# Two pairs finished on the Pool engine, and one pair's feed-forward stage moved from step 6 to step 7

A Trainium2 kernel in raw Bass, reviewed for correctness before it was run.

## The reference

~~~python
import numpy as np
import jax
import jax.numpy as jnp
def _softmax(x, axis=-1):
    return jax.nn.softmax(x, axis=axis)
def _gelu(x):
    return jax.nn.gelu(x, approximate=True)
def _silu(x):
    return jax.nn.silu(x)
def _sigmoid(x):
    return jax.nn.sigmoid(x)
def _layernorm(x, axis=-1, eps=1e-05):
    m = jnp.mean(x, axis=axis, keepdims=True)
    v = jnp.var(x, axis=axis, keepdims=True)
    return (x - m) / jnp.sqrt(v + eps)
def _scatter_add(tgt, idx, src, axis=0):
    return tgt.at[idx].add(src)
def _segment_sum(src, seg, n):
    return jax.ops.segment_sum(src, seg, n)
kernel_name = 'mk_flamingo_gated_d1_seqx_r4_bf30a1'
def setup_inputs(seed: int=0):
    np.random.seed(seed)
    _w = jnp.asarray
    def _rec_inputs():
        import jax
        import jax.numpy as jnp
        _rk = jax.random.key(seed)
        x = -0.0003929 + 0.9999 * jax.random.normal(jax.random.fold_in(_rk, 1), (16, 128, 256), jnp.float32)
        _lenS = 128 - jax.random.randint(jax.random.fold_in(_rk, 7), (16,), 0, max(1, 128 // 4) + 1, jnp.int32)
        _lenS2 = 128 - jax.random.randint(jax.random.fold_in(_rk, 8), (16,), 0, max(1, 128 // 4) + 1, jnp.int32)
        _ctx_1024P = jax.random.normal(jax.random.fold_in(_rk, 11), (16, 16, 256), jnp.float32)
        _ctx_1024c = jax.random.dirichlet(jax.random.fold_in(_rk, 511), 0.3 * jnp.ones((16,), jnp.float32), (16, 128))
        _ctx_1024t = jnp.einsum('bsk,bkd->bsd', _ctx_1024c, _ctx_1024P)
        _ctx_1024t = _ctx_1024t * jax.lax.rsqrt(jnp.mean(jnp.square(_ctx_1024t)) + 1e-12) * 0.953939
        ctx_1024 = 2.81802e-05 + 1.00001 * (_ctx_1024t + 0.3 * jax.random.normal(jax.random.fold_in(_rk, 611), (16, 128, 256), jnp.float32))
        _g = jax.random.normal(jax.random.fold_in(_rk, 9001), (2, 1), jnp.float32)
        _g = jnp.sign(_g) * jnp.maximum(jnp.abs(_g), 1.0) + (_g == 0) * 1.0
        g_xattn = _g[0]
        g_ffn = _g[1]
        return (x, ctx_1024, g_xattn, g_ffn)
    x, ctx_1024, g_xattn, g_ffn = _rec_inputs()
    def _L0_xattn_setup():
        import jax, jax.numpy as jnp
        import numpy as np
        WINDOW_SIZE = 20
        NEG_BIG = -100000000.0
        def band_mask(S):
            idx = jnp.arange(S)
            return jnp.where(jnp.abs(idx[:, None] - idx[None, :]) <= WINDOW_SIZE, 0.0, NEG_BIG).astype(jnp.float32)
        key = jax.random.key(seed)
        k1, k2, k3, k4 = jax.random.split(key, 4)
        B, S, Dq, Dk = (8, 512, 256, 256)
        queries = jax.random.normal(k1, (B, S, Dq), dtype=jnp.float32)
        keys = jax.random.normal(k2, (B, S, Dk), dtype=jnp.float32)
        lim = 1.0 / np.sqrt(Dk)
        W_reduce = jax.random.uniform(k3, (Dq, Dk), jnp.float32, -lim, lim)
        b_reduce = jax.random.uniform(k4, (Dq,), jnp.float32, -lim, lim)
        return {'queries': queries, 'keys': keys, 'W_reduce': W_reduce, 'b_reduce': b_reduce}
    _L0_xattn_all = _L0_xattn_setup()
    _L0_xattn_in = {k: v for k, v in _L0_xattn_all.items() if k in ('W_reduce', 'b_reduce')}
    del _L0_xattn_all
    def _L0_ffn_setup():
        import jax, jax.numpy as jnp
        import numpy as np
        FEATURES = 256
        D_IN = 256
        def fp8_gemm_optimized(x, input_scale, kernel, kernel_scale):
            s_in = input_scale[0]
            s_k = kernel_scale[0]
            x_q = (x.astype(jnp.float32) / s_in).astype(jnp.float8_e4m3fn)
            k_q = (kernel.astype(jnp.float32) / s_k).astype(jnp.float8_e4m3fn)
            y = jnp.dot(x_q.astype(jnp.float32), k_q.astype(jnp.float32), preferred_element_type=jnp.float32)
            return y * (s_in * s_k)
        key = jax.random.key(seed)
        kx, kk, kb = jax.random.split(key, 3)
        x = jax.random.normal(kx, (4, 2048, D_IN), dtype=jnp.float32)
        limit = np.sqrt(6.0 / (D_IN + FEATURES)).astype(np.float32)
        kernel = jax.random.uniform(kk, (D_IN, FEATURES), dtype=jnp.float32, minval=-limit, maxval=limit).astype(jnp.bfloat16)
        input_scale = jnp.ones((1,), dtype=jnp.float32)
        kernel_scale = jnp.ones((1,), dtype=jnp.float32)
        bias = jnp.zeros((FEATURES,), dtype=jnp.bfloat16)
        return {'x': x, 'kernel': kernel, 'input_scale': input_scale, 'kernel_scale': kernel_scale, 'bias': bias}
    _L0_ffn_all = _L0_ffn_setup()
    _L0_ffn_in = {k: v for k, v in _L0_ffn_all.items() if k in ('kernel', 'input_scale', 'kernel_scale', 'bias')}
    del _L0_ffn_all
    return {'x': x, 'ctx_1024': ctx_1024, 'g_xattn': g_xattn, 'g_ffn': g_ffn, 'L0_xattn_W_reduce': _L0_xattn_in['W_reduce'], 'L0_xattn_b_reduce': _L0_xattn_in['b_reduce'], 'L0_ffn_kernel': _L0_ffn_in['kernel'], 'L0_ffn_input_scale': _L0_ffn_in['input_scale'], 'L0_ffn_kernel_scale': _L0_ffn_in['kernel_scale'], 'L0_ffn_bias': _L0_ffn_in['bias']}
def reference(x, ctx_1024, g_xattn, g_ffn, L0_xattn_W_reduce, L0_xattn_b_reduce, L0_ffn_kernel, L0_ffn_input_scale, L0_ffn_kernel_scale, L0_ffn_bias):
    import jax
    import jax.numpy as jnp
    def _L0_xattn_ref(queries, keys, W_reduce, b_reduce):
        import jax, jax.numpy as jnp
        import numpy as np
        WINDOW_SIZE = 20
        NEG_BIG = -100000000.0
        def band_mask(S):
            idx = jnp.arange(S)
            return jnp.where(jnp.abs(idx[:, None] - idx[None, :]) <= WINDOW_SIZE, 0.0, NEG_BIG).astype(jnp.float32)
        values = keys
        keys_r = jnp.einsum('bkd,qd->bkq', keys, W_reduce) + b_reduce
        sims = jnp.einsum('bqd,bkd->bqk', queries, keys_r)
        sims = sims + band_mask(queries.shape[1])
        weights = jax.nn.softmax(sims, axis=-1)
        return jnp.einsum('bqk,bkd->bqd', weights, values)
    def _L0_ffn_ref(x, kernel, input_scale, kernel_scale, bias):
        import jax, jax.numpy as jnp
        import numpy as np
        FEATURES = 256
        D_IN = 256
        def fp8_gemm_optimized(x, input_scale, kernel, kernel_scale):
            s_in = input_scale[0]
            s_k = kernel_scale[0]
            x_q = (x.astype(jnp.float32) / s_in).astype(jnp.float8_e4m3fn)
            k_q = (kernel.astype(jnp.float32) / s_k).astype(jnp.float8_e4m3fn)
            y = jnp.dot(x_q.astype(jnp.float32), k_q.astype(jnp.float32), preferred_element_type=jnp.float32)
            return y * (s_in * s_k)
        dtype = jnp.bfloat16
        x = x.astype(dtype)
        orig_shape = x.shape
        x2 = x.reshape(-1, x.shape[-1])
        y = fp8_gemm_optimized(x2, input_scale, kernel, kernel_scale)
        y = y.astype(dtype) + bias
        return y.reshape(orig_shape[:-1] + (FEATURES,))
    x = x + jnp.tanh(g_xattn[0]) * _L0_xattn_ref(_layernorm(x, axis=-1), ctx_1024, L0_xattn_W_reduce, L0_xattn_b_reduce)
    x = x + jnp.tanh(g_ffn[0]) * _L0_ffn_ref(_layernorm(x, axis=-1), L0_ffn_kernel, L0_ffn_input_scale, L0_ffn_kernel_scale, L0_ffn_bias)
    return x
_drawn_inputs = setup_inputs
def setup_inputs(seed=0):
    import zlib
    import numpy as np
    out = dict(_drawn_inputs(seed))
    spreads = {'L0_ffn_bias': (0.0, 0.1)}
    factors = {}
    for name, (base, spread) in spreads.items():
        noise = np.random.default_rng([zlib.crc32(name.encode()), seed]).standard_normal(out[name].shape)
        drawn = base * np.exp(spread * noise) if base else spread * noise
        out[name] = jnp.asarray(drawn.astype(out[name].dtype))
    for name, factor in factors.items():
        out[name] = (out[name] * factor).astype(out[name].dtype)
    return out
~~~

## The kernel before

This version passed the check below.

~~~python
from contextlib import ExitStack
import concourse.bass as bass
from concourse import mybir
F32 = mybir.dt.float32
BF16 = mybir.dt.bfloat16
FP8 = mybir.dt.float8e4
I32 = mybir.dt.int32
ALU = mybir.AluOpType
ACT = mybir.ActivationFunctionType
P = 128
WINDOW = 20
EPS = 1e-5
OUTSIDE = 1e30
ROUND_4_BITS = 1.5 * 2.0 ** 20
E4M3_LEAST_NORMAL = 2.0 ** -6
E4M3_LARGEST_FINITE = 3.4e38 / 464
CHIP_E4M3_LARGEST = 240.0
WARM_UP = 8
def flamingo_block(nc, x, x_t, ctx, ctx_t, w_t, small, ffn_consts, out):
    D = 256
    DC = D // P
    PAIR = 2 * D
    PAIRS = x.shape[1] // PAIR
    NB = 2
    LAST = PAIRS - 1
    ASIDE = LAST - 2
    assert x.shape[0] == P and PAIRS >= 8 and PAIRS % 2 == 0
    with ExitStack() as stack:
        def sb(name, shape, dt=F32):
            return stack.enter_context(nc.sbuf_tensor(name, shape, dt))
        def bank(name, shape, dt=F32):
            return stack.enter_context(nc.psum_tensor(name, shape, dt))
        def sem(name):
            return stack.enter_context(nc.semaphore(name))
        x_sb = sb("x_sb", [P, PAIRS * PAIR])
        ctx_sb = sb("ctx_sb", [P, PAIRS * PAIR])
        ctxt_sb = sb("ctxt_sb", [P, PAIRS * PAIR])
        xt_sb = sb("xt_sb", [P, 2, DC, NB, P])
        keys_sb = sb("keys_sb", [P, 2, DC, NB, P])
        neg_sb = sb("neg_sb", [P, 2, NB, P])
        probs_sb = sb("probs_sb", [P, 2, NB, P])
        probst_sb = sb("probst_sb", [P, 2, NB, P])
        normed_sb = sb("normed_sb", [P, 2, NB, DC, P], BF16)
        quant_sb = sb("quant_sb", [P, 2, NB, DC, P], FP8)
        scaled_sb = sb("scaled_sb", [P, NB, DC * P])
        wide_sb = sb("wide_sb", [P, 2, NB, DC, P], BF16)
        y_sb = sb("y_sb", [P, 2, NB, D], BF16)
        gated_sb = sb("gated_sb", [P, NB * D])
        negmin_sb = sb("negmin_sb", [P, 2, NB])
        rowsum_sb = sb("rowsum_sb", [P, 2, NB])
        recip_sb = sb("recip_sb", [P, 2, NB])
        bn1_sb = sb("bn1_sb", [P, 2, NB, 6])
        mv1_sb = sb("mv1_sb", [P, 2, NB, 2])
        var1_sb = sb("var1_sb", [P, 2, NB])
        rstd1_sb = sb("rstd1_sb", [P, 2, NB])
        bn2_sb = sb("bn2_sb", [P, 2, NB, 6])
        mv2_sb = sb("mv2_sb", [P, 2, NB, 2])
        var2_sb = sb("var2_sb", [P, 2, NB])
        negmean2_sb = sb("negmean2_sb", [P, 2, NB])
        rstd2_sb = sb("rstd2_sb", [P, 2, NB])
        w_sb = sb("w_sb", [P, DC, D])
        wc_sb = sb("wc_sb", [P, DC, D])
        wstat_sb = sb("wstat_sb", [P, DC + 1, 6])
        wmean_sb = sb("wmean_sb", [P, DC + 1, 2])
        small_sb = sb("small_sb", [P, 4 + DC + D])
        scal_sb = small_sb[:, 0:4]
        bcol_sb = small_sb[:, 4:4 + DC]
        brow_sb = small_sb[:, 4 + DC:4 + DC + D]
        bc_sb = sb("bc_sb", [P, DC])
        ffnc_sb = sb("ffnc_sb", [P, (DC + NB) * D], BF16)
        wf_sb = ffnc_sb[:, 0:DC * D]
        bias_sb = ffnc_sb[:, DC * D:(DC + NB) * D].rearrange("p (b f) -> p b f", b=NB)
        wq_sb = sb("wq_sb", [P, DC, D], BF16)
        tanh_sb = sb("tanh_sb", [P, 2])
        inv_sb = sb("inv_sb", [P, 2])
        prod_sb = sb("prod_sb", [P, 1])
        half_sb = sb("half_sb", [P, NB])
        band_sb = sb("band_sb", [P, P])
        ident_sb = sb("ident_sb", [P, P])
        identb_sb = sb("identb_sb", [P, P], BF16)
        is_wide_sb = sb("is_wide_sb", [P, 1], I32)
        wscaled_sb = sb("wscaled_sb", [P, DC * D])
        magic_sb = sb("magic_sb", [P, DC * D])
        rounded_sb = sb("rounded_sb", [P, DC * D], BF16)
        spoil_sb = sb("spoil_sb", [P, DC * D], BF16)
        warm_sb = sb("warm_sb", [P, PAIR], BF16)
        keys_ps = bank("keys_ps", [P, DC, NB * P])
        scores_ps = [bank(f"scores_ps{h}", [P, 512]) for h in range(NB)]
        probst_ps = bank("probst_ps", [P, 4, P])
        attn_ps = [bank(f"attn_ps{h}", [P, 512]) for h in range(NB)]
        normedt_ps = bank("normedt_ps", [P, 2 * NB, DC, P], BF16)
        ffn_ps = bank("ffn_ps", [P, NB, D])
        def normedt_at(p, h):
            if p == LAST and h == 1:
                return scores_ps[1][:, 0:P].bitcast(BF16).rearrange("p (c r) -> p c r", c=DC)
            return normedt_ps[:, h]
        def keys_at(p, o):
            return ffn_ps[:, 0] if p == 0 and o == 1 else keys_ps[:, o, :]
        def ffn_at(p, h):
            return (attn_ps[0], scores_ps[0])[h][:, 0:D] if p == LAST else ffn_ps[:, h, :]
        x_landed = [sem("x_landed0"), sem("x_landed1")]
        xt_landed = [sem("xt_landed0"), sem("xt_landed1")]
        ctx_landed = [sem("ctx_landed0"), sem("ctx_landed1")]
        ctxt_landed = [sem("ctxt_landed0"), sem("ctxt_landed1")]
        w_landed = [sem("w_landed0"), sem("w_landed1")]
        small_landed = sem("small_landed")
        ffn_landed = sem("ffn_landed")
        stored = sem("stored")
        pool_step = sem("pool_step")
        consts_made = sem("consts_made")
        tanh_made = sem("tanh_made")
        scales_made = sem("scales_made")
        wstats_done = sem("wstats_done")
        wmeans_done = sem("wmeans_done")
        w_centred = sem("w_centred")
        b_centred = sem("b_centred")
        zeros_made = sem("zeros_made")
        wide_decided = sem("wide_decided")
        magic_made = sem("magic_made")
        weights_rounded = sem("weights_rounded")
        dve_step = sem("dve_step")
        wq_made = sem("wq_made")
        keys_done = sem("keys_done")
        first_keys_copied = sem("first_keys_copied")
        keys_copied = sem("keys_copied")
        scores_done = sem("scores_done")
        masked = sem("masked")
        probs_done = sem("probs_done")
        probst_done = sem("probst_done")
        probst_copied = sem("probst_copied")
        attn_done = sem("attn_done")
        recip_done = sem("recip_done")
        resid_done = sem("resid_done")
        bn1_done = sem("bn1_done")
        stats1_done = sem("stats1_done")
        var1_done = sem("var1_done")
        rstd1_done = sem("rstd1_done")
        bn2_done = sem("bn2_done")
        stats2_done = sem("stats2_done")
        var2_done = sem("var2_done")
        rstd2_done = sem("rstd2_done")
        var2_last = sem("var2_last")
        normed = sem("normed")
        normedt_done = sem("normedt_done")
        quantized = sem("quantized")
        scaled_done = sem("scaled_done")
        ffn_done = sem("ffn_done")
        y_copied = sem("y_copied")
        y_biased = sem("y_biased")
        result_done = sem("result_done")
        aside_done = sem("aside_done")
        block = stack.enter_context(nc.Block())
        def landed_count(p, parity):
            return (p - parity) * 8 + 16
        def take_magic(link, u, magic):
            link(nc.vector.tensor_scalar(magic.bitcast(I32), u.bitcast(I32), 0x7F800000, None, ALU.bitwise_and))
            return nc.vector.tensor_scalar(magic, magic, E4M3_LEAST_NORMAL, ROUND_4_BITS, ALU.max, ALU.mult)
        def spoil_overflows(link, rounded, zeros_or_nan, out_e4m3):
            link(nc.vector.tensor_scalar(zeros_or_nan, rounded, E4M3_LARGEST_FINITE, 0.0, ALU.mult, ALU.mult))
            return nc.vector.tensor_tensor(out_e4m3, rounded, zeros_or_nan, ALU.add)
        def branch(engine, program):
            engine.wait_ge(wide_decided, 1)
            is_wide = engine.value_load(is_wide_sb[0:1, 0:1], min_val=0, max_val=1)
            with engine.If(is_wide == 0):
                program(False)
            with engine.Else():
                program(True)
        def cols(p, start, size):
            return bass.ds(p * PAIR + start, size)
        @block.sync
        def _(sp):
            def load(p, parity, first=False):
                for dst, src, landed in ((ctxt_sb, ctx_t, ctxt_landed), (x_sb, x, x_landed), (ctx_sb, ctx, ctx_landed)):
                    if not first:
                        sp.wait_ge(landed[parity], landed_count(p - 2, parity))
                    sp.dma_start(dst[:, cols(p, 0, PAIR)], src[:, cols(p, 0, PAIR)]).then_inc(landed[parity], 16)
                    if dst is x_sb and first and p == 0:
                        sp.dma_start(ffnc_sb[:, :], ffn_consts).then_inc(ffn_landed, 16)
                    if dst is ctxt_sb:
                        if first and p == 0:
                            sp.dma_start(small_sb[:, :], small).then_inc(small_landed, 16)
                        if not first:
                            sp.wait_ge(scores_done, (p - 2) * NB + NB)
                        sp.dma_start(xt_sb[:, parity].rearrange("p c b r -> p (c b r)"),
                                     x_t[:, cols(p, 0, PAIR)]).then_inc(xt_landed[parity], 16)
            def store(p):
                if p == ASIDE:
                    sp.wait_ge(aside_done, 2)
                else:
                    sp.wait_ge(result_done, p * NB + (NB if p < ASIDE else 0))
                sp.dma_start(out[:, cols(p, 0, PAIR)], x_sb[:, cols(p, 0, PAIR)]).then_inc(stored, 16)
            def store_last(h):
                sp.wait_ge(result_done, (LAST - 1) * NB + h + 1)
                sp.dma_start(out[:, cols(LAST, h * D, D)], x_sb[:, cols(LAST, h * D, D)]).then_inc(stored, 16)
            def step(i, parity):
                if i + 2 < PAIRS:
                    load(i + 2, parity)
                if i >= 3:
                    store(i - 3)
            for c in range(DC):
                sp.dma_start(w_sb[:, c, :], w_t[:, c * D:(c + 1) * D]).then_inc(w_landed[c], 16)
            load(0, 0, first=True)
            load(1, 1, first=True)
            for i in range(PAIRS):
                step(i, i % 2)
            store(LAST - 1)
            store(ASIDE)
            for h in range(NB):
                store_last(h)
            sp.wait_ge(stored, 16 * (LAST + NB))
        @block.gpsimd
        def _(pool):
            made = [0]
            def link(ins):
                made[0] += 1
                ins.then_inc(pool_step, 1)
                pool.wait_ge(pool_step, made[0])
            link(nc.gpsimd.memset(ident_sb[:, :], 0.0))
            link(nc.gpsimd.affine_select(out=ident_sb[:, :], in_=ident_sb[:, :], compare_op=ALU.not_equal, fill=1.0,
                                         base=0, pattern=[[-1, P]], channel_multiplier=1))
            link(nc.gpsimd.memset(half_sb[:, :], -0.5))
            link(nc.gpsimd.memset(band_sb[:, :], 0.0))
            link(nc.gpsimd.affine_select(out=band_sb[:, :], in_=band_sb[:, :], compare_op=ALU.is_ge, fill=OUTSIDE,
                                         base=WINDOW, pattern=[[-1, P]], channel_multiplier=1))
            link(nc.gpsimd.affine_select(out=band_sb[:, :], in_=band_sb[:, :], compare_op=ALU.is_ge, fill=OUTSIDE,
                                         base=WINDOW, pattern=[[1, P]], channel_multiplier=-1))
            nc.gpsimd.tensor_copy(identb_sb[:, :], ident_sb[:, :]).then_inc(consts_made, 1)
            def rstd1(p, s):
                pool.wait_ge(stats1_done, p * NB + NB)
                nc.gpsimd.tensor_scalar(var1_sb[:, s, :], mv1_sb[:, s, :, 1], 1.0, EPS,
                                        ALU.mult, ALU.add).then_inc(var1_done, 1)
                pool.wait_ge(var1_done, p + 1)
                nc.gpsimd.tensor_tensor(rstd1_sb[:, s, :], var1_sb[:, s, :], half_sb[:, :],
                                        ALU.pow).then_inc(rstd1_done, 1)
            def norm2(p, s):
                pool.wait_ge(stats2_done, p * NB + NB)
                nc.gpsimd.tensor_scalar(var2_sb[:, s, :], mv2_sb[:, s, :, 1], 1.0, EPS,
                                        ALU.mult, ALU.add).then_inc(var2_done, 1)
                nc.gpsimd.tensor_scalar(negmean2_sb[:, s, :], mv2_sb[:, s, :, 0], -1.0, 0.0,
                                        ALU.mult, ALU.add).then_inc(var2_done, 1)
                pool.wait_ge(var2_done, p * 2 + 2)
                nc.gpsimd.tensor_tensor(rstd2_sb[:, s, :], var2_sb[:, s, :], half_sb[:, :],
                                        ALU.pow).then_inc(rstd2_done, 1)
                pool.wait_ge(rstd2_done, p + 1)
                for h in range(NB):
                    nc.gpsimd.tensor_scalar(normed_sb[:, s, h].rearrange("p c r -> p (c r)"), x_sb[:, cols(p, h * D, D)],
                                            negmean2_sb[:, s, h:h + 1], rstd2_sb[:, s, h:h + 1],
                                            ALU.add, ALU.mult).then_inc(normed, 1)
            def step(i, parity):
                if i + 1 < PAIRS:
                    rstd1(i + 1, 1 - parity)
                if i >= 1:
                    norm2(i - 1, 1 - parity)
            pool.wait_ge(small_landed, 16)
            nc.gpsimd.tensor_scalar(is_wide_sb[:, :], scal_sb[:, 2:3], scal_sb[:, 2:3], D / CHIP_E4M3_LARGEST ** 2,
                                    ALU.mult, ALU.is_lt).then_inc(wide_decided, 1)
            def round_weights():
                pool.wait_ge(magic_made, 1)
                nc.gpsimd.tensor_tensor(wscaled_sb[:, :], wscaled_sb[:, :], magic_sb[:, :],
                                        ALU.add).then_inc(weights_rounded, 1)
                pool.wait_ge(weights_rounded, 1)
                nc.gpsimd.tensor_tensor(rounded_sb[:, :], wscaled_sb[:, :], magic_sb[:, :],
                                        ALU.subtract).then_inc(weights_rounded, 1)
            rstd1(0, 0)
            round_weights()
            for i in range(PAIRS):
                step(i, i % 2)
            for h in range(NB):
                pool.wait_ge(var2_last, h + 1)
                nc.gpsimd.tensor_tensor(rstd2_sb[:, LAST % 2, h:h + 1], var2_sb[:, LAST % 2, h:h + 1], half_sb[:, 0:1],
                                        ALU.pow).then_inc(rstd2_done, 1)
            pool.wait_ge(y_biased, ASIDE + 1)
            nc.gpsimd.tensor_scalar(gated_sb[:, :], y_sb[:, ASIDE % 2].rearrange("p b f -> p (b f)"),
                                    tanh_sb[:, 1:2], 0.0, ALU.mult, ALU.add).then_inc(aside_done, 1)
            pool.wait_ge(aside_done, 1)
            xs = x_sb[:, cols(ASIDE, 0, PAIR)]
            nc.gpsimd.tensor_tensor(xs, xs, gated_sb[:, :], ALU.add).then_inc(aside_done, 1)
        @block.scalar
        def _(act):
            nc.scalar.preload_act_table(ACT.Exp)
            act.wait_ge(small_landed, 16)
            nc.scalar.activation(tanh_sb[:, :], scal_sb[:, 0:2], ACT.Tanh).then_inc(tanh_made, 1)
            def copy_keys(p, s):
                for c in range(DC):
                    act.wait_ge(keys_done, p + DC if p != 0 else c + 1)
                    ins = nc.scalar.activation(keys_sb[:, s, c].rearrange("p b k -> p (b k)"), keys_at(p, c),
                                               ACT.Identity, bias=bc_sb[:, c:c + 1])
                    if p == 0:
                        ins.then_inc(first_keys_copied, 1)
                if p > 0:
                    ins.then_inc(keys_copied, 1)
            def softmax(p, s):
                for h in range(NB):
                    act.wait_ge(masked, p * NB + h + 1)
                    nc.scalar.activation(probs_sb[:, s, h], neg_sb[:, s, h], ACT.Exp, bias=negmin_sb[:, s, h:h + 1],
                                         scale=-1.0, accum_out=rowsum_sb[:, s, h:h + 1]).then_inc(probs_done, 1)
            def copy_probst(p, s):
                act.wait_ge(probst_done, p + 1)
                if p == 0:
                    act.wait_ge(tanh_made, 1)
                nc.scalar.activation(probst_sb[:, s], probst_ps[:, 0:NB, :], ACT.Copy,
                                     scale=tanh_sb[:, 0:1]).then_inc(probst_copied, 1)
            def scale_wide(p, h):
                nc.scalar.activation(scaled_sb[:, h], normedt_at(p, h).rearrange("p c r -> p (c r)"), ACT.Copy,
                                     scale=inv_sb[:, 0:1]).then_inc(scaled_done, 1)
            def quantize(p, s, wide):
                act.wait_ge(normedt_done, p + 1)
                if p == 0:
                    act.wait_ge(scales_made, 2)
                if wide:
                    for h in range(NB):
                        scale_wide(p, h)
                    return
                nc.scalar.activation(quant_sb[:, s].rearrange("p b c r -> p (b c r)"),
                                     normedt_ps[:, 0:NB].rearrange("p b c r -> p (b c r)"), ACT.Copy,
                                     scale=inv_sb[:, 0:1], saturate=False).then_inc(quantized, 1)
            def copy_y(p, s):
                act.wait_ge(ffn_done, p + 1)
                if p >= 2:
                    act.wait_ge(result_done, (p - 1) * NB)
                nc.scalar.activation(y_sb[:, s], ffn_ps[:, :, :], ACT.Copy, scale=prod_sb[:, 0:1]).then_inc(y_copied, 1)
            def quantize_last(h, wide):
                act.wait_ge(normedt_done, LAST + h + 1)
                if wide:
                    scale_wide(LAST, h)
                    return
                nc.scalar.activation(quant_sb[:, LAST % 2, h], normedt_at(LAST, h), ACT.Copy,
                                     scale=inv_sb[:, 0:1], saturate=False).then_inc(quantized, 1)
            def copy_y_last(h):
                act.wait_ge(ffn_done, LAST + h + 1)
                act.wait_ge(aside_done, 1)
                nc.scalar.activation(y_sb[:, LAST % 2, h], ffn_at(LAST, h), ACT.Copy,
                                     scale=prod_sb[:, 0:1]).then_inc(y_copied, 1)
            def program(wide):
                def step(i, parity):
                    softmax(i, parity)
                    if i >= 2:
                        quantize(i - 2, parity, wide)
                    copy_probst(i, parity)
                    if i < LAST:
                        copy_keys(i + 1, 1 - parity)
                    if i >= 2:
                        copy_y(i - 2, parity)
                act.wait_ge(b_centred, 1)
                copy_keys(0, 0)
                for i in range(PAIRS):
                    step(i, i % 2)
                quantize(LAST - 1, 1 - LAST % 2, wide)
                copy_y(LAST - 1, 1 - LAST % 2)
                quantize_last(0, wide)
                quantize_last(1, wide)
                for h in range(NB):
                    copy_y_last(h)
            branch(act, program)
        @block.vector
        def _(dve):
            made = [0]
            def link(ins):
                made[0] += 1
                ins.then_inc(dve_step, 1)
                dve.wait_ge(dve_step, made[0])
            def centre_weights():
                for c in range(DC):
                    dve.wait_ge(w_landed[c], 16)
                    nc.vector.bn_stats(wstat_sb[:, c, :], w_sb[:, c, :]).then_inc(wstats_done, 1)
                for c in range(DC):
                    dve.wait_ge(wstats_done, c + 1)
                    nc.vector.bn_aggr(wmean_sb[:, c, :], wstat_sb[:, c, :]).then_inc(wmeans_done, 1)
                for o in range(DC):
                    for c in range(DC):
                        dve.wait_ge(wmeans_done, c + 1)
                        nc.vector.tensor_scalar(wc_sb[:, c, o * P:(o + 1) * P], w_sb[:, c, o * P:(o + 1) * P],
                                                wmean_sb[:, c, 0:1], -1.0,
                                                ALU.subtract, ALU.mult).then_inc(w_centred, 1)
            def centre_bias():
                dve.wait_ge(small_landed, 16)
                link(nc.vector.bn_stats(wstat_sb[:, DC, :], brow_sb))
                link(nc.vector.bn_aggr(wmean_sb[:, DC, :], wstat_sb[:, DC, :]))
                nc.vector.tensor_scalar(bc_sb[:, :], bcol_sb, wmean_sb[:, DC, 0:1], -1.0,
                                        ALU.subtract, ALU.mult).then_inc(b_centred, 1)
            def scales():
                nc.vector.tensor_scalar(prod_sb[:, :], scal_sb[:, 2:3], scal_sb[:, 3:4], None,
                                        ALU.mult).then_inc(scales_made, 1)
                nc.vector.reciprocal(inv_sb[:, :], scal_sb[:, 2:4]).then_inc(scales_made, 1)
            def scale_weights():
                dve.wait_ge(ffn_landed, 16)
                dve.wait_ge(scales_made, 2)
                link(nc.vector.tensor_scalar(wscaled_sb[:, :], wf_sb, inv_sb[:, 1:2], None, ALU.mult))
                take_magic(link, wscaled_sb[:, :], magic_sb[:, :]).then_inc(magic_made, 1)
            def finish_weights():
                dve.wait_ge(weights_rounded, 2)
                spoil_overflows(link, rounded_sb[:, :], spoil_sb[:, :],
                                wq_sb[:, :, :].rearrange("p c f -> p (c f)")).then_inc(wq_made, 1)
            def bn1(p, s, h):
                if h == 0:
                    dve.wait_ge(x_landed[s], landed_count(p, s))
                nc.vector.bn_stats(bn1_sb[:, s, h, :], x_sb[:, cols(p, h * D, D)]).then_inc(bn1_done, 1)
            def aggr1(p, s):
                dve.wait_ge(bn1_done, p * NB + NB)
                for h in range(NB):
                    nc.vector.bn_aggr(mv1_sb[:, s, h, :], bn1_sb[:, s, h, :]).then_inc(stats1_done, 1)
            def mask(p, s):
                dve.wait_ge(rstd1_done, p + 1)
                for h in range(NB):
                    dve.wait_ge(scores_done, p * NB + h + 1)
                    nc.vector.tensor_tensor_reduce(neg_sb[:, s, h], scores_ps[h][:, 0:P], band_sb[:, :],
                                                   rstd1_sb[:, s, h:h + 1], 3e38, ALU.add, ALU.min,
                                                   negmin_sb[:, s, h:h + 1]).then_inc(masked, 1)
            def residual(p, s):
                dve.wait_ge(recip_done, p + 1)
                for h in range(NB):
                    dve.wait_ge(attn_done, p * NB + h + 1)
                    xs = x_sb[:, cols(p, h * D, D)]
                    nc.vector.scalar_tensor_tensor(out=xs, in0=attn_ps[h][:, 0:D], scalar=recip_sb[:, s, h:h + 1], in1=xs,
                                                   op0=ALU.mult, op1=ALU.add).then_inc(resid_done, 1)
            def bn2(p, s, h):
                dve.wait_ge(resid_done, p * NB + h + 1)
                nc.vector.bn_stats(bn2_sb[:, s, h, :], x_sb[:, cols(p, h * D, D)]).then_inc(bn2_done, 1)
            def aggr2(p, s):
                dve.wait_ge(bn2_done, p * NB + NB)
                for h in range(NB):
                    nc.vector.bn_aggr(mv2_sb[:, s, h, :], bn2_sb[:, s, h, :]).then_inc(stats2_done, 1)
            def reciprocal(p, s):
                dve.wait_ge(probs_done, p * NB + NB)
                nc.vector.reciprocal(recip_sb[:, s, :], rowsum_sb[:, s, :]).then_inc(recip_done, 1)
            def add_bias(p, s):
                dve.wait_ge(y_copied, p + 1)
                nc.vector.tensor_tensor(y_sb[:, s], y_sb[:, s], bias_sb, ALU.add).then_inc(y_biased, 1)
            def result(p, s, h):
                dve.wait_ge(y_biased, p + 1 + (h if p == LAST else 0))
                xs = x_sb[:, cols(p, h * D, D)]
                nc.vector.scalar_tensor_tensor(out=xs, in0=y_sb[:, s, h], scalar=tanh_sb[:, 1:2], in1=xs,
                                               op0=ALU.mult, op1=ALU.add).then_inc(result_done, 1)
            def round_wide(p, s, h):
                dve.wait_ge(scaled_done, p * NB + h + 1)
                magic, rounded = magic_sb[:, 0:DC * P], rounded_sb[:, 0:DC * P]
                link(take_magic(link, scaled_sb[:, h], magic))
                link(nc.vector.tensor_tensor(scaled_sb[:, h], scaled_sb[:, h], magic, ALU.add))
                link(nc.vector.tensor_tensor(rounded, scaled_sb[:, h], magic, ALU.subtract))
                ins = spoil_overflows(link, rounded, spoil_sb[:, 0:DC * P],
                                      wide_sb[:, s, h].rearrange("p c r -> p (c r)"))
                if p == LAST or h == NB - 1:
                    ins.then_inc(quantized, 1)
            def variance_last(h):
                s = LAST % 2
                dve.wait_ge(bn2_done, LAST * NB + h + 1)
                nc.vector.bn_aggr(mv2_sb[:, s, h, :], bn2_sb[:, s, h, :]).then_inc(stats2_done, 1)
                dve.wait_ge(stats2_done, LAST * NB + h + 1)
                nc.vector.tensor_scalar(var2_sb[:, s, h:h + 1], mv2_sb[:, s, h, 1:2], EPS, None,
                                        ALU.add).then_inc(var2_last, 1)
            def norm_last(h):
                s = LAST % 2
                dve.wait_ge(rstd2_done, LAST + h + 1)
                nc.vector.tensor_scalar(normed_sb[:, s, h].rearrange("p c r -> p (c r)"), x_sb[:, cols(LAST, h * D, D)],
                                        mv2_sb[:, s, h, 0:1], rstd2_sb[:, s, h:h + 1],
                                        ALU.subtract, ALU.mult).then_inc(normed, 1)
            def finish_last(h):
                s = LAST % 2
                dve.wait_ge(y_copied, LAST + h + 1)
                nc.vector.tensor_tensor(y_sb[:, s, h], y_sb[:, s, h], bias_sb[:, h], ALU.add).then_inc(y_biased, 1)
                result(LAST, s, h)
            def program(wide):
                made[0] = steps_before
                def step(i, parity):
                    other = 1 - parity
                    if i >= 1:
                        residual(i - 1, other)
                    mask(i, parity)
                    if i < LAST:
                        bn1(i + 1, other, 0)
                        bn1(i + 1, other, 1)
                    if i >= 1:
                        bn2(i - 1, other, 0)
                    if i < LAST:
                        aggr1(i + 1, other)
                    if i >= 1:
                        bn2(i - 1, other, 1)
                    reciprocal(i, parity)
                    if i >= 1:
                        aggr2(i - 1, other)
                    if i >= 3:
                        add_bias(i - 3, other)
                        for h in range(NB):
                            result(i - 3, other, h)
                    if i == 0:
                        finish_weights()
                    if wide and i >= 2:
                        for h in range(NB):
                            round_wide(i - 2, parity, h)
                bn1(0, 0, 0)
                bn1(0, 0, 1)
                aggr1(0, 0)
                scale_weights()
                dve.wait_ge(tanh_made, 1)
                dve.wait_ge(consts_made, 1)
                for i in range(PAIRS):
                    step(i, i % 2)
                dve.wait_ge(rstd2_done, LAST - 1)
                dve.wait_ge(normedt_done, LAST - 1)
                residual(LAST, LAST % 2)
                for h in range(NB):
                    bn2(LAST, LAST % 2, h)
                    variance_last(h)
                norm_last(0)
                add_bias(ASIDE, ASIDE % 2)
                norm_last(1)
                if wide:
                    for h in range(NB):
                        round_wide(LAST - 1, 1 - LAST % 2, h)
                add_bias(LAST - 1, 1 - LAST % 2)
                for h in range(NB):
                    result(LAST - 1, 1 - LAST % 2, h)
                for h in range(NB):
                    if wide:
                        round_wide(LAST, LAST % 2, h)
                    finish_last(h)
            nc.vector.memset(warm_sb[:, :].bitcast(F32), 0.0).then_inc(zeros_made, 1)
            centre_weights()
            centre_bias()
            scales()
            steps_before = made[0]
            branch(dve, program)
        @block.tensor
        def _(pe):
            def keys(p, s, o):
                if o == 0:
                    pe.wait_ge(ctxt_landed[s], landed_count(p, s))
                    if p == 1:
                        pe.wait_ge(first_keys_copied, 1)
                    elif p > 1:
                        pe.wait_ge(keys_copied, p - 1)
                for c in range(DC):
                    if p == 0:
                        pe.wait_ge(w_centred, o * DC + c + 1)
                    ins = nc.tensor.matmul(keys_at(p, o), wc_sb[:, c, o * P:(o + 1) * P],
                                           ctxt_sb[:, cols(p, c * NB * P, NB * P)],
                                           start=(c == 0), stop=(c == DC - 1))
                if o == DC - 1 or p == 0:
                    ins.then_inc(keys_done, 1)
            def scores_product(s, h, c):
                return nc.tensor.matmul(scores_ps[h][:, 0:P], xt_sb[:, s, c, h, :], keys_sb[:, s, c, h, :],
                                        start=(c == 0), stop=(c == DC - 1))
            def first_scores():
                pe.wait_ge(xt_landed[0], landed_count(0, 0))
                for c in range(DC):
                    pe.wait_ge(first_keys_copied, c + 1)
                    for h in range(NB):
                        ins = scores_product(0, h, c)
                        if c == DC - 1:
                            ins.then_inc(scores_done, 1)
            def scores(p, s):
                pe.wait_ge(xt_landed[s], landed_count(p, s))
                pe.wait_ge(keys_copied, p)
                pe.wait_ge(masked, p * NB)
                for h in range(NB):
                    for c in range(DC):
                        ins = scores_product(s, h, c)
                    ins.then_inc(scores_done, 1)
            def transpose_probs(p, s):
                pe.wait_ge(probs_done, p * NB + NB)
                if p != 0:
                    pe.wait_ge(probst_copied, p)
                for h in range(NB):
                    ins = nc.tensor.transpose(probst_ps[:, h, :], probs_sb[:, s, h], ident_sb[:, :])
                ins.then_inc(probst_done, 1)
            def attend(p, s):
                pe.wait_ge(ctx_landed[s], landed_count(p, s))
                pe.wait_ge(probst_copied, p + 1)
                if p != 0:
                    pe.wait_ge(resid_done, p * NB)
                for h in range(NB):
                    nc.tensor.matmul(attn_ps[h][:, 0:D], probst_sb[:, s, h], ctx_sb[:, cols(p, h * D, D)],
                                     start=True, stop=True).then_inc(attn_done, 1)
            def transpose_normed(p, s, batches):
                pe.wait_ge(normed, p * NB + batches[-1] + 1)
                if p == LAST and batches[0] == 1:
                    pe.wait_ge(masked, PAIRS * NB)
                elif p != 0:
                    pe.wait_ge(quantized, p)
                for h in batches:
                    for c in range(DC):
                        ins = nc.tensor.transpose(normedt_at(p, h)[:, c, :], normed_sb[:, s, h, c, :], identb_sb[:, :])
                ins.then_inc(normedt_done, 1)
            def ffn(p, s, batches, wide):
                pe.wait_ge(quantized, p + 1 + (batches[0] if p == LAST else 0))
                if p == 0:
                    pe.wait_ge(wq_made, 1)
                elif p < LAST:
                    pe.wait_ge(y_copied, p)
                elif batches[0] == 0:
                    pe.wait_ge(resid_done, LAST * NB + 1)
                else:
                    pe.wait_ge(masked, PAIRS * NB)
                for h in batches:
                    for c in range(DC):
                        ins = nc.tensor.matmul(ffn_at(p, h), (wide_sb if wide else quant_sb)[:, s, h, c, :], wq_sb[:, c, :],
                                               start=(c == 0), stop=(c == DC - 1))
                ins.then_inc(ffn_done, 1)
            def program(wide):
                def step(i, parity):
                    if i == 0:
                        first_scores()
                    else:
                        scores(i, parity)
                    if i < LAST:
                        keys(i + 1, 1 - parity, 0)
                    if i >= 2:
                        transpose_normed(i - 2, parity, range(NB))
                    transpose_probs(i, parity)
                    if i < LAST:
                        keys(i + 1, 1 - parity, 1)
                    if i >= 2:
                        ffn(i - 2, parity, range(NB), wide)
                    attend(i, parity)
                pe.wait_ge(consts_made, 1)
                for i in range(PAIRS):
                    step(i, i % 2)
                transpose_normed(LAST - 1, 1 - LAST % 2, range(NB))
                ffn(LAST - 1, 1 - LAST % 2, range(NB), wide)
                for h in range(NB):
                    transpose_normed(LAST, LAST % 2, [h])
                for h in range(NB):
                    ffn(LAST, LAST % 2, [h], wide)
            pe.wait_ge(zeros_made, 1)
            for _ in range(WARM_UP):
                nc.tensor.matmul(attn_ps[0][:, 0:PAIR], warm_sb[:, 0:P], warm_sb[:, :], start=True, stop=True)
            for o in range(DC):
                keys(0, 0, o)
            branch(pe, program)
def kernel(x, ctx_1024, g_xattn, g_ffn, L0_xattn_W_reduce, L0_xattn_b_reduce, L0_ffn_kernel, L0_ffn_input_scale,
           L0_ffn_kernel_scale, L0_ffn_bias):
    import numpy as np
    import concourse.bacc as bacc
    from concourse.bass_utils import run_bass_kernel_spmd
    x, ctx, w, wf = (np.asarray(a) for a in (x, ctx_1024, L0_xattn_W_reduce, L0_ffn_kernel))
    B, S, D = x.shape
    chunks = D // P
    def rows(a):
        return np.ascontiguousarray(a.transpose(1, 0, 2).reshape(S, B * D))
    def features(a):
        return np.ascontiguousarray(a.reshape(B // 2, 2, S, chunks, P).transpose(4, 0, 3, 1, 2).reshape(P, B * D))
    def across(a):
        return np.broadcast_to(np.asarray(a), (P, a.shape[0]))
    arrays = {
        "x": rows(x),
        "x_t": features(x),
        "ctx": rows(ctx),
        "ctx_t": features(ctx),
        "w_t": np.ascontiguousarray(w.T.reshape(chunks, P, D).transpose(1, 0, 2).reshape(P, chunks * D)),
        "small": np.concatenate([*(across(a) for a in (g_xattn, g_ffn, L0_ffn_input_scale, L0_ffn_kernel_scale)),
                                 np.asarray(L0_xattn_b_reduce).reshape(chunks, P).T, across(L0_xattn_b_reduce)], axis=1),
        "ffn_consts": np.concatenate([wf.reshape(chunks, P, D).transpose(1, 0, 2).reshape(P, chunks * D),
                                      across(L0_ffn_bias), across(L0_ffn_bias)], axis=1),
    }
    nc = bacc.Bacc("TRN2", target_bir_lowering=False, num_devices=1)
    args = [nc.dram_tensor(f"in_{name}", a.shape, mybir.dt.from_np(a.dtype), kind="ExternalInput").ap()
            for name, a in arrays.items()]
    out = nc.dram_tensor("out", (S, B * D), F32, kind="ExternalOutput").ap()
    flamingo_block(nc, *args, out)
    r = run_bass_kernel_spmd(nc, [{f"in_{name}": a for name, a in arrays.items()}], core_ids=[0])
    got = r.results[0]["out"]
    return np.ascontiguousarray(got.reshape(S, B, D).transpose(1, 0, 2))
~~~

## The change

The change relieves the Vector engine near the end of the pipeline by giving the Pool engine the gated residual of two pairs, `LAST - 4` and `LAST - 2`, instead of one. Step `LAST - 1` does no feed-forward work, and step `LAST` handles pairs `LAST - 3` and `LAST - 2` back to back, as listed by `ffn_pairs`. Waits that counted Vector results now go through `results_of_dve`, and the Pool engine gets one extra wait before it reuses a normalised-row slot.

~~~diff
--- before.py
+++ after.py
@@ -22,9 +22,9 @@
     PAIR = 2 * D
     PAIRS = x.shape[1] // PAIR
     NB = 2
     LAST = PAIRS - 1
-    ASIDE = LAST - 2
+    ASIDE = (LAST - 4, LAST - 2)
     assert x.shape[0] == P and PAIRS >= 8 and PAIRS % 2 == 0
     with ExitStack() as stack:
         def sb(name, shape, dt=F32):
             return stack.enter_context(nc.sbuf_tensor(name, shape, dt))
@@ -151,8 +151,12 @@
         aside_done = sem("aside_done")
         block = stack.enter_context(nc.Block())
         def landed_count(p, parity):
             return (p - parity) * 8 + 16
+        def results_of_dve(p):
+            return NB * (p + 1 - sum(a <= p for a in ASIDE))
+        def ffn_pairs(i):
+            return {LAST: (LAST - 3, LAST - 2), LAST - 1: ()}.get(i, (i - 2,) if i >= 2 else ())
         def take_magic(link, u, magic):
             link(nc.vector.tensor_scalar(magic.bitcast(I32), u.bitcast(I32), 0x7F800000, None, ALU.bitwise_and))
             return nc.vector.tensor_scalar(magic, magic, E4M3_LEAST_NORMAL, ROUND_4_BITS, ALU.max, ALU.mult)
         def spoil_overflows(link, rounded, zeros_or_nan, out_e4m3):
@@ -183,15 +187,15 @@
                             sp.wait_ge(scores_done, (p - 2) * NB + NB)
                         sp.dma_start(xt_sb[:, parity].rearrange("p c b r -> p (c b r)"),
                                      x_t[:, cols(p, 0, PAIR)]).then_inc(xt_landed[parity], 16)
             def store(p):
-                if p == ASIDE:
-                    sp.wait_ge(aside_done, 2)
+                if p in ASIDE:
+                    sp.wait_ge(aside_done, 2 * ASIDE.index(p) + 2)
                 else:
-                    sp.wait_ge(result_done, p * NB + (NB if p < ASIDE else 0))
+                    sp.wait_ge(result_done, results_of_dve(p))
                 sp.dma_start(out[:, cols(p, 0, PAIR)], x_sb[:, cols(p, 0, PAIR)]).then_inc(stored, 16)
             def store_last(h):
-                sp.wait_ge(result_done, (LAST - 1) * NB + h + 1)
+                sp.wait_ge(result_done, results_of_dve(LAST - 1) + h + 1)
                 sp.dma_start(out[:, cols(LAST, h * D, D)], x_sb[:, cols(LAST, h * D, D)]).then_inc(stored, 16)
             def step(i, parity):
                 if i + 2 < PAIRS:
                     load(i + 2, parity)
@@ -203,9 +207,9 @@
             load(1, 1, first=True)
             for i in range(PAIRS):
                 step(i, i % 2)
             store(LAST - 1)
-            store(ASIDE)
+            store(ASIDE[-1])
             for h in range(NB):
                 store_last(h)
             sp.wait_ge(stored, 16 * (LAST + NB))
         @block.gpsimd
@@ -232,8 +236,10 @@
                 pool.wait_ge(var1_done, p + 1)
                 nc.gpsimd.tensor_tensor(rstd1_sb[:, s, :], var1_sb[:, s, :], half_sb[:, :],
                                         ALU.pow).then_inc(rstd1_done, 1)
             def norm2(p, s):
+                if p == LAST - 1:
+                    pool.wait_ge(normedt_done, p - 1)
                 pool.wait_ge(stats2_done, p * NB + NB)
                 nc.gpsimd.tensor_scalar(var2_sb[:, s, :], mv2_sb[:, s, :, 1], 1.0, EPS,
                                         ALU.mult, ALU.add).then_inc(var2_done, 1)
                 nc.gpsimd.tensor_scalar(negmean2_sb[:, s, :], mv2_sb[:, s, :, 0], -1.0, 0.0,
@@ -245,13 +251,23 @@
                 for h in range(NB):
                     nc.gpsimd.tensor_scalar(normed_sb[:, s, h].rearrange("p c r -> p (c r)"), x_sb[:, cols(p, h * D, D)],
                                             negmean2_sb[:, s, h:h + 1], rstd2_sb[:, s, h:h + 1],
                                             ALU.add, ALU.mult).then_inc(normed, 1)
+            def result_aside(p):
+                n = 2 * ASIDE.index(p)
+                pool.wait_ge(y_biased, p + 1)
+                nc.gpsimd.tensor_scalar(gated_sb[:, :], y_sb[:, p % 2].rearrange("p b f -> p (b f)"),
+                                        tanh_sb[:, 1:2], 0.0, ALU.mult, ALU.add).then_inc(aside_done, 1)
+                pool.wait_ge(aside_done, n + 1)
+                xs = x_sb[:, cols(p, 0, PAIR)]
+                nc.gpsimd.tensor_tensor(xs, xs, gated_sb[:, :], ALU.add).then_inc(aside_done, 1)
             def step(i, parity):
                 if i + 1 < PAIRS:
                     rstd1(i + 1, 1 - parity)
                 if i >= 1:
                     norm2(i - 1, 1 - parity)
+                if i - 3 == ASIDE[0]:
+                    result_aside(ASIDE[0])
             pool.wait_ge(small_landed, 16)
             nc.gpsimd.tensor_scalar(is_wide_sb[:, :], scal_sb[:, 2:3], scal_sb[:, 2:3], D / CHIP_E4M3_LARGEST ** 2,
                                     ALU.mult, ALU.is_lt).then_inc(wide_decided, 1)
             def round_weights():
@@ -268,14 +284,9 @@
             for h in range(NB):
                 pool.wait_ge(var2_last, h + 1)
                 nc.gpsimd.tensor_tensor(rstd2_sb[:, LAST % 2, h:h + 1], var2_sb[:, LAST % 2, h:h + 1], half_sb[:, 0:1],
                                         ALU.pow).then_inc(rstd2_done, 1)
-            pool.wait_ge(y_biased, ASIDE + 1)
-            nc.gpsimd.tensor_scalar(gated_sb[:, :], y_sb[:, ASIDE % 2].rearrange("p b f -> p (b f)"),
-                                    tanh_sb[:, 1:2], 0.0, ALU.mult, ALU.add).then_inc(aside_done, 1)
-            pool.wait_ge(aside_done, 1)
-            xs = x_sb[:, cols(ASIDE, 0, PAIR)]
-            nc.gpsimd.tensor_tensor(xs, xs, gated_sb[:, :], ALU.add).then_inc(aside_done, 1)
+            result_aside(ASIDE[1])
         @block.scalar
         def _(act):
             nc.scalar.preload_act_table(ACT.Exp)
             act.wait_ge(small_landed, 16)
@@ -315,10 +326,12 @@
                                      normedt_ps[:, 0:NB].rearrange("p b c r -> p (b c r)"), ACT.Copy,
                                      scale=inv_sb[:, 0:1], saturate=False).then_inc(quantized, 1)
             def copy_y(p, s):
                 act.wait_ge(ffn_done, p + 1)
-                if p >= 2:
-                    act.wait_ge(result_done, (p - 1) * NB)
+                if p - 2 in ASIDE:
+                    act.wait_ge(aside_done, 2 * ASIDE.index(p - 2) + 1)
+                elif p >= 2:
+                    act.wait_ge(result_done, results_of_dve(p - 2))
                 nc.scalar.activation(y_sb[:, s], ffn_ps[:, :, :], ACT.Copy, scale=prod_sb[:, 0:1]).then_inc(y_copied, 1)
             def quantize_last(h, wide):
                 act.wait_ge(normedt_done, LAST + h + 1)
                 if wide:
@@ -327,21 +340,24 @@
                 nc.scalar.activation(quant_sb[:, LAST % 2, h], normedt_at(LAST, h), ACT.Copy,
                                      scale=inv_sb[:, 0:1], saturate=False).then_inc(quantized, 1)
             def copy_y_last(h):
                 act.wait_ge(ffn_done, LAST + h + 1)
-                act.wait_ge(aside_done, 1)
+                act.wait_ge(aside_done, 3)
                 nc.scalar.activation(y_sb[:, LAST % 2, h], ffn_at(LAST, h), ACT.Copy,
                                      scale=prod_sb[:, 0:1]).then_inc(y_copied, 1)
             def program(wide):
                 def step(i, parity):
                     softmax(i, parity)
-                    if i >= 2:
-                        quantize(i - 2, parity, wide)
+                    for p in ffn_pairs(i)[:1]:
+                        quantize(p, p % 2, wide)
                     copy_probst(i, parity)
                     if i < LAST:
                         copy_keys(i + 1, 1 - parity)
-                    if i >= 2:
-                        copy_y(i - 2, parity)
+                    for p in ffn_pairs(i)[:1]:
+                        copy_y(p, p % 2)
+                    for p in ffn_pairs(i)[1:]:
+                        quantize(p, p % 2, wide)
+                        copy_y(p, p % 2)
                 act.wait_ge(b_centred, 1)
                 copy_keys(0, 0)
                 for i in range(PAIRS):
                     step(i, i % 2)
@@ -440,8 +456,11 @@
                 ins = spoil_overflows(link, rounded, spoil_sb[:, 0:DC * P],
                                       wide_sb[:, s, h].rearrange("p c r -> p (c r)"))
                 if p == LAST or h == NB - 1:
                     ins.then_inc(quantized, 1)
+            def round_wide_pair(p):
+                for h in range(NB):
+                    round_wide(p, p % 2, h)
             def variance_last(h):
                 s = LAST % 2
                 dve.wait_ge(bn2_done, LAST * NB + h + 1)
                 nc.vector.bn_aggr(mv2_sb[:, s, h, :], bn2_sb[:, s, h, :]).then_inc(stats2_done, 1)
@@ -477,17 +496,20 @@
                         bn2(i - 1, other, 1)
                     reciprocal(i, parity)
                     if i >= 1:
                         aggr2(i - 1, other)
+                    if wide and i == LAST:
+                        round_wide_pair(LAST - 3)
                     if i >= 3:
                         add_bias(i - 3, other)
-                        for h in range(NB):
-                            result(i - 3, other, h)
+                        if i - 3 not in ASIDE:
+                            for h in range(NB):
+                                result(i - 3, other, h)
                     if i == 0:
                         finish_weights()
-                    if wide and i >= 2:
-                        for h in range(NB):
-                            round_wide(i - 2, parity, h)
+                    if wide:
+                        for p in ffn_pairs(i)[-1:]:
+                            round_wide_pair(p)
                 bn1(0, 0, 0)
                 bn1(0, 0, 1)
                 aggr1(0, 0)
                 scale_weights()
@@ -501,13 +523,12 @@
                 for h in range(NB):
                     bn2(LAST, LAST % 2, h)
                     variance_last(h)
                 norm_last(0)
-                add_bias(ASIDE, ASIDE % 2)
+                add_bias(LAST - 2, LAST % 2)
                 norm_last(1)
                 if wide:
-                    for h in range(NB):
-                        round_wide(LAST - 1, 1 - LAST % 2, h)
+                    round_wide_pair(LAST - 1)
                 add_bias(LAST - 1, 1 - LAST % 2)
                 for h in range(NB):
                     result(LAST - 1, 1 - LAST % 2, h)
                 for h in range(NB):
@@ -603,16 +624,20 @@
                     else:
                         scores(i, parity)
                     if i < LAST:
                         keys(i + 1, 1 - parity, 0)
-                    if i >= 2:
-                        transpose_normed(i - 2, parity, range(NB))
+                    for p in ffn_pairs(i)[:1]:
+                        transpose_normed(p, p % 2, range(NB))
                     transpose_probs(i, parity)
                     if i < LAST:
                         keys(i + 1, 1 - parity, 1)
-                    if i >= 2:
-                        ffn(i - 2, parity, range(NB), wide)
+                    for p in ffn_pairs(i)[:1]:
+                        ffn(p, p % 2, range(NB), wide)
+                    for p in ffn_pairs(i)[1:]:
+                        transpose_normed(p, p % 2, range(NB))
                     attend(i, parity)
+                    for p in ffn_pairs(i)[1:]:
+                        ffn(p, p % 2, range(NB), wide)
                 pe.wait_ge(consts_made, 1)
                 for i in range(PAIRS):
                     step(i, i % 2)
                 transpose_normed(LAST - 1, 1 - LAST % 2, range(NB))
~~~

## The check

The check is the build for the chip, then a run in the instruction-level simulator with its race detector on. The run must end, and the outputs must be finite and agree with the reference within bounds. The ways it can end:

A. it passes
B. a data race: two accesses to the same memory (SBUF, PSUM or DRAM) that nothing orders, a PSUM bank conflict among them
C. a semaphore race: a wait that different increments can meet, or an increment or clear that is not ordered with a wait and can change what the wait sees
D. deadlock or hang: instructions wait on each other for ever, whether the build finds the cycle, the simulator stops, or the run times out
E. NaN or inf turns up in an output or on the way
F. wrong values: finite, but they differ from the reference by more than the check allows
G. a read of memory that was never written or still holds another tile's data, or an access out of bounds
H. the build refuses the kernel: no space, an operand or instruction that the hardware rules do not allow, or a check of the builder such as low-precision accumulation
I. the chip stops the program with an error

## The review, before the run

With `x` at 128 by 4096, PAIRS is 8, LAST is 7 and ASIDE is (3, 5). `ffn_pairs` gives 0, 1, 2, 3 in steps 2 to 5, nothing in step 6, and (4, 5) in step 7. Pair 6 follows the loop.

**Result counts.** The Vector engine finishes pairs 0, 1, 2, 4, 6, 7, so `result_done` reaches 2, 4, 6, 8, 10, 12.
- `results_of_dve` gives 6 for pair 2, 8 for pair 4 and 10 for pair 6.
- `store_last` waits for 11 and 12.
- Seven pair stores and two half stores make 144, which equals `16 * (LAST + NB)`.

**aside_done.** Only Pool increments it: gate 3, add 3, gate 5, add 5.
- Store 3 waits for 2 and store 5 for 4.
- `copy_y(5)` waits for 1 and `copy_y_last` for 3.
- Each of the last two waits covers the gate's read of `y_sb` slot 1 before ACT rewrites it.
- `copy_y(6)` rewrites slot 0 after `result_done` 8, which is pair 4.

**normed_sb slot 0, the riskiest reuse.** Normally `norm2(p)` is safe because `transpose_normed(p - 2)` precedes `attend(p)` on PE. For pair 6 that no longer holds, since pair 4 is transposed in step 7. The new `pool.wait_ge(normedt_done, p - 1)` waits for 5, meaning pairs 0 to 4 are transposed. That also covers `negmean2_sb` and `rstd2_sb` slot 0, because those transposes waited on `normed`.

**bn2_sb and mv2_sb slot 0 for pair 6.** The old chain through PE step 6 is gone. `mask(7)` still waits for `rstd1_done` 8. Pool issues `rstd1(7)` after `norm2(4)`, which waited for `stats2_done` and `var2_done`. `mask(7)` precedes `bn2(6)` and `aggr2(6)`, so both slots are free.

**Slot 1 for pair 7.** `dve.wait_ge(rstd2_done, LAST - 1)` and `dve.wait_ge(normedt_done, LAST - 1)` each need 6. Pair 5 is still normalised in Pool step 6 and transposed in PE step 7, so both can be met and still protect the slot.

**PSUM.**
- `normedt_ps`: transposing pair 5 waits for `quantized` 5, after ACT has read pair 4.
- `ffn_ps`: `ffn(5)` waits for `y_copied` 5.
- The borrowed `attn_ps` and `scores_ps` banks keep their `resid_done` and `masked` waits.

**Deadlock, step 7.** PE runs scores 7, transpose 4, probs 7, ffn 4, transpose 5, attend 7, ffn 5. ACT runs softmax 7, quantize 4, probst 7, y 4, quantize 5, y 5. `ffn(4)` needs quantize 4 and `y_copied` 4, which ACT posts in step 5. `attend(7)` needs probst 7 and `resid_done` 14, which the Vector engine posts at the start of its step 7. Vector `add_bias(4)` needs y 4, and nothing before y 4 needs later Vector work.

Pool's `result_aside(3)` in step 6 needs `y_biased` 4. That comes from `add_bias(3)`, whose `copy_y(3)` ran in ACT step 5. Pool has already posted `rstd1(7)` and `norm2(5)`. All loads are issued before store 3 blocks the sync queue.

**Wide branch.** Input scale 1 does not select it, but it also orders: round 4, bias 4, result 4, round 5. `scale_wide(5)` follows `copy_y(4)`, so the single `scaled_sb` is free.

**gated_sb deserves least trust.** Gate 5 overwrites what add 3 read, and Pool never waits for `aside_done` 2 in between. Pool completes in order and waits for `var2_done` 14 from `norm2(6)`, issued after add 3, so the read has finished. The unchanged code already relies on Pool order: pair 6's `normed` increments precede those of `norm_last` only through the later `rstd2_done`. The accesses are also partition-local, and as the Trainium skill's GPSIMD Engine Reference describes, each Pool core keeps its own partitions.

**Shapes and numerics.** Slots use `p % 2`. `result_aside` repeats the earlier fp32 arithmetic. No new tensor is read unwritten.

A 0.90, B 0.04, C 0.015, D 0.02, E 0.003, F 0.012, G 0.003, H 0.005, I 0.002

Forecast: A

## The result

The version passed the check.

## An earlier try

An earlier version of this change failed with a data race:

~~~text
RaceCondition: Single-core race (core 0)
WRITE(normed_sb) without proper synchronization with prior op READ(normed_sb) which is PE instruction #133, but this WRITE is only synchronized with PE instructions through #132.
Prior Instruction I-1542 :  PE Matmult wait:S[quantized]>=4 out=[dt.bfloat16@normedt_ps_set:[[1024, 128], [1, 128]]] in=[dt.bfloat16@identb_sb_set:[[128, 128], [1, 128]], dt.bfloat16@normed_sb_set:[[1024, 128], [1, 128]]] start_tensor_calc=True stop_tensor_calc=True is_transpose=True tile_size=(128, 128) tile_position=(0, 0) 
Current Instruction I-248 :  PL TensorScalarPtr wait:S[rstd2_done]>=7 out=[dt.bfloat16@normed_sb_set:[[1024, 128], [1, 256]]] in=[dt.float32@x_sb_set+3072:[[4096, 128], [1, 256]], dt.float32@negmean2_sb_set:[[4, 128], [1, 1]], dt.float32@rstd2_sb_set:[[4, 128], [1, 1]]] op0=AluOpType.add reverse0=False op1=AluOpType.mult reverse1=False apply_transpose=False is_tensor_scalar_addr=False is_scalar_tensor_tensor=False is_tensor_tensor_scan=False negate_second_output=False  update:S[normed]++1
~~~

From that version to this one:

~~~diff
--- before.py
+++ after.py
@@ -237,6 +237,8 @@
                 nc.gpsimd.tensor_tensor(rstd1_sb[:, s, :], var1_sb[:, s, :], half_sb[:, :],
                                         ALU.pow).then_inc(rstd1_done, 1)
             def norm2(p, s):
+                if p == LAST - 1:
+                    pool.wait_ge(normedt_done, p - 1)
                 pool.wait_ge(stats2_done, p * NB + NB)
                 nc.gpsimd.tensor_scalar(var2_sb[:, s, :], mv2_sb[:, s, :, 1], 1.0, EPS,
                                         ALU.mult, ALU.add).then_inc(var2_done, 1)
~~~

## Which parts matter

Each of these was run through the same check:

- the change without its part at lines 319 to 338 (from `if p >= 2:`) of the kernel before: deadlocked ("DeadlockException: Deadlock detected! / simulate(): machine quiescent with 17 timeline(s) still parked — deadlock: /   core 0 I-121: parked on SemWait { wait: SyncWait { sync_type: semaphore, id: 154, ant_name: Some("result_done"), wait_mode: sem_ge_imm, wait_value: Some(8), wait_reg: None }, receive_overhead_ns: 0 }")

## Why

With PAIRS at 8, LAST is 7 and `ASIDE` is (3, 5). Pair 4's transposes on PE move from step 6 to step 7. Two consequences had to be repaired, and the runs shown decide both.

**Reuse of `normed_sb` slot 0.** `norm2(6)` overwrites the rows that `transpose_normed(4)` reads.
- Before the change, PE did that transpose in step 6, ahead of `attend(6)`. `norm2(6)` depends on `attend(6)` through `residual(6)`, `bn2(6)` and `aggr2(6)`, so the order came from PE's program order (and from ACT's, where `quantize(4)` stood before `copy_probst(6)`), and no wait on Pool named it.
- After the move, `transpose_normed(4)` sits behind `scores(7)`, so that chain no longer covers it.
- The earlier try shows the gap. Its write carries `wait:S[rstd2_done]>=7` and reads `x_sb_set+3072`, which is 6 × 512, so it is pair 6. The prior read is a transpose with `wait:S[quantized]>=4`, which is `transpose_normed(4)`.
- The only difference from that try to this version is `pool.wait_ge(normedt_done, p - 1)` under `if p == LAST - 1:`. For p = 6 it waits for 5, the count reached once pairs 0 to 4 are transposed.
- By the count, a wait for `p - 2` would be met by pair 3 and leave the race open (not run).
- The wait makes no cycle. `transpose_normed(4)` needs `normed` 10 from `norm2(4)`, which stands two Pool steps earlier, and `quantized` 4.

**ACT must follow the same schedule as PE.** The left-out run restored lines 319 to 338. These hold the old waits in `copy_y` and `copy_y_last`, and also `if i >= 2:` with `quantize(i - 2, parity, wide)`. It deadlocked.
- In ACT's step 6, `quantize(4)` then stands before `copy_probst(6)` and waits for `normedt_done` 5.
- In PE's code, `attend(6)` stands before step 7's `transpose_normed(4)` and waits for `probst_copied` 7, which `copy_probst(6)` posts.
- So ACT waits for PE's later instruction and PE for ACT's later one.

The one printed line is parked on `result_done` at 8. Both `store(4)` and the old `copy_y(5)` wait for 8, but ACT is stuck in its step 6 and `copy_y(5)` stands in step 7, so by the code the line is `store(4)`. Count 8 comes from `result(4)`, behind the stall, so the line shows a victim.

The old count in `copy_y` would also be wrong on its own. For pair 6 it asks for `(p - 1) * NB` = 10, which only pair 6's own result supplies, and that result needs `copy_y(6)`. The stall in step 6 came before this, and the old waits alone were not run.

**Counts.** The Vector engine finishes pairs 0, 1, 2, 4, 6 and 7, so `result_done` ends at 12. `results_of_dve` gives 6, 8 and 10 for pairs 2, 4 and 6, and `store_last` asks for 11 and 12. Each pair handled on Pool raises `aside_done` by two, so `copy_y(5)` waits for 1, the stores of pairs 3 and 5 for 2 and 4, and `copy_y_last` for 3.

**`y_sb`.** ACT rewrites slot 1 for pair 5 only after the gate of pair 3 has read it (`aside_done` 1). It rewrites slot 0 for pair 6 only after `result_done` 8.

**PSUM in step 7.** Pairs 4 and 5 share `normedt_ps` and `ffn_ps` back to back. `transpose_normed(5)` waits for `quantized` 5, and `ffn(5)` for `y_copied` 5.

**`gated_sb`.** Gate 5 follows add 3 on Pool with no wait on `aside_done` 2. Pool's in-order queue and the later `var2_done` wait in `norm2(6)` separate them. The detector accepted it.

**Not settled.** The input scale is 1, so `is_wide_sb` is 0 and the wide branch, with its reordered `round_wide_pair` calls, was not run. Any gain in time is not shown either.

## On a chip

The simulator pass leaves open the reuse of `gated_sb` without a direct wait. The GPSIMD Engine Reference says consecutive Pool instructions do not synchronise the cores, while each core keeps its own 16 partitions; both accesses stay within a partition, so the reuse should be safe there, but no chip run is shown.

## The review in hindsight

The review was right, and the deciding step was under "normed_sb slot 0, the riskiest reuse". It named the old order through `attend(p)` on PE, said "For pair 6 that no longer holds, since pair 4 is transposed in step 7", and checked that `normedt_done` 5 means pairs 0 to 4. That is the very race the earlier try reported.

The step 7 deadlock walk listed ACT and PE in the same pair order. The run with ACT's old lines 319 to 338 put back, which by the code stalls already in step 6, shows that such agreement carries weight. The counts of `result_done` and `aside_done` were worked out with numbers and are correct.

It named `gated_sb` as deserving least trust, but gave reasons it is safe, and the check raised nothing there. The wide branch was traced by reading only and remains not run.

## What to carry to other kernels

When a stage moves to a later step, look for buffers whose reuse was safe only because the old program order put the reader ahead of some other awaited instruction; here that hidden order vanished and one explicit wait replaced it. Move the stage on every engine that takes part, since one engine left partly on the old schedule deadlocked here. When some results move to another engine, recount each threshold on the old semaphore over all trips.
